# Four conditioned layers: gated MLP, two attention blocks, grid operator

A Trainium2 kernel in Tile, and a series of changes to it. Each change is traced through the code, then its result is given.

The setup part loads weights and builds the conditioning tensors once, using a pool that closes before the main loop. The main loop runs over the batch and steps two generators in turn, `layers_01(b, res)` and `layers_23(b - 1, ...)`, one `yield` at a time, so that two batch elements are in flight. TensorE does the projections, scores, transposes and stencils into the PSUM pools `ps_mm`, `ps_sc` and `ps_tr`, while VectorE and ScalarE evacuate PSUM and, with GpSimd, normalise and apply functions, and SP issues the loads and stores. Attention stores negated scores, takes their minimum, and evaluates exp(min - value) with the row sum accumulated beside it. Tile derives all waits from the tile accesses, and the `bufs` counts of each tag bound how far the two streams can run ahead.

## The inputs

The reference program's inputs, by name, type and shape:

~~~text
x: float32 [32, 256, 256]
condB_t: float32 [32]
itok_B_34_63: int32 [32]
fside_Bx16xSxS_0: float32 [32, 16, 256, 256]
condB_dt: float32 [32]
condB_gatescore: float32 [32]
mask_Bx1xSxS_bk0: bool [32, 1, 256, 256]
L0_cond_W1: float32 [128, 512]
L0_cond_b1: float32 [512]
L0_cond_W2: float32 [512, 512]
L0_cond_b2: float32 [512]
L0_cond_Wsc: float32 [512, 256]
L0_cond_bsc: float32 [256]
L0_cond_Wsh: float32 [512, 256]
L0_cond_bsh: float32 [256]
L0_cond_gamma: float32 [256, 256]
L0_cond_beta: float32 [256, 256]
L0_cond_W_in: float32 [256, 256]
L0_cond_b_in: float32 [256]
L0_cond_W_out: float32 [256, 256]
L0_cond_b_out: float32 [256]
L1_cond_W_ada: float32 [256, 512]
L1_cond_b_ada: float32 [512]
L1_cond_Wq: float32 [256, 256]
L1_cond_bq: float32 [256]
L1_cond_Wk: float32 [256, 256]
L1_cond_bk: float32 [256]
L1_cond_Wv: float32 [256, 256]
L1_cond_bv: float32 [256]
L1_cond_Wo: float32 [256, 256]
L1_cond_bo: float32 [256]
L1_cond_W1: float32 [256, 1024]
L1_cond_b1: float32 [1024]
L1_cond_W2: float32 [1024, 256]
L1_cond_b2: float32 [256]
L1_cond_g2: float32 [256]
L1_cond_beta2: float32 [256]
L2_cond_A_grid: float32 [2, 256, 256]
L2_cond_B_grid: float32 [3, 256, 256]
L3_cond_Wq: float32 [256, 256]
L3_cond_bq: float32 [256]
L3_cond_Wk: float32 [256, 256]
L3_cond_bk: float32 [256]
L3_cond_Wv: float32 [256, 256]
L3_cond_bv: float32 [256]
L3_cond_Wo: float32 [256, 256]
L3_cond_bo: float32 [256]
L3_cond_W1: float32 [256, 1024]
L3_cond_b1: float32 [1024]
L3_cond_W2: float32 [1024, 256]
L3_cond_b2: float32 [256]
L3_cond_gamma1: float32 [256]
L3_cond_beta1: float32 [256]
L3_cond_gamma2: float32 [256]
L3_cond_beta2: float32 [256]
~~~

## The kernel

This version passes the check below.

~~~python
import math
from contextlib import ExitStack
import numpy as np
import concourse.bass as bass
import concourse.tile as tile
from concourse import mybir
from concourse._compat import with_exitstack
from concourse.masks import make_identity
F32 = mybir.dt.float32
I32 = mybir.dt.int32
U8 = mybir.dt.uint8
AF = mybir.ActivationFunctionType
ALU = mybir.AluOpType
AX = mybir.AxisListType
PSUM = bass.MemoryType.PSUM
P = 128
B, S, D, H, HD, FF, E = 32, 256, 256, 16, 16, 1024, 128
C2 = 2
NFC = FF // P
HQ = 4
EPS = 1e-5
BIG = 1e30
MAGIC = 12582912.0
INV_2PI = 1.0 / (2.0 * math.pi)
PI2_1 = 6.28125
PI2_2 = float(np.float32(round((2.0 * math.pi - PI2_1) * 2**22) / 2**22))
PI2_3 = float(np.float32(2.0 * math.pi - PI2_1 - PI2_2))
PI_IN = 3.1415925
_NP_CONSTS = None
def _constants():
    def freqs(half):
        step = np.float32(-math.log(10000.0) / (half - 1))
        return np.exp(np.arange(half, dtype=np.float32) * step).astype(np.float32)
    f0 = freqs(E // 2)
    freq = np.stack([np.concatenate([f0, f0]), freqs(D // 2)], axis=1)
    grad = np.zeros((S, S), np.float32)
    grad2 = np.zeros((S, S), np.float32)
    for i in range(1, S - 1):
        grad[i, i - 1], grad[i, i + 1] = -0.5, 0.5
        grad2[i, i - 1], grad2[i, i], grad2[i, i + 1] = 1.0, -2.0, 1.0
    grad[0, :3] = (-1.5, 2.0, -0.5)
    grad[-1, -3:] = (0.5, -2.0, 1.5)
    grad2[0, :4] = (2.0, -5.0, 4.0, -1.0)
    grad2[-1, -4:] = (-1.0, 4.0, -5.0, 2.0)
    stencil = np.stack([grad.T, grad2.T]).copy()
    edge = np.zeros((3, 2, 4), np.float32)
    edge[0] = [[-3.0, 4.0, -1.0, 0.0], [0.0, 1.0, -4.0, 3.0]]
    edge[1] = -0.5 * edge[0]
    edge[2] = [[1.0, -2.5, 2.0, -0.5], [-0.5, 2.0, -2.5, 1.0]]
    edge = np.broadcast_to(edge.reshape(1, 24), (P, 24))
    odd = (np.arange(P) // HD) % 2
    parity = np.where(np.stack([odd == 0, odd == 1], axis=1), -1.0 / math.sqrt(HD), 0.0).astype(np.float32)
    causal = np.zeros((P, S), np.float32)
    causal[:, P:] = np.where(np.arange(P)[None, :] > np.arange(P)[:, None], BIG, 0.0)
    return {
        "freq": np.ascontiguousarray(freq, np.float32),
        "stencil": stencil,
        "edge": np.ascontiguousarray(edge, np.float32),
        "parity": np.ascontiguousarray(parity, np.float32),
        "causal": causal,
    }
@with_exitstack
def kernel_body(ctx: ExitStack, tc: tile.TileContext, io, out, n_batch=B):
    nc = tc.nc
    pe, dve, act, pool, sync = nc.tensor, nc.vector, nc.scalar, nc.gpsimd, nc.sync
    const = ctx.enter_context(tc.tile_pool(name="const", bufs=1))
    def ctile(name, shape, dtype=F32):
        return const.tile(shape, dtype, tag=name, name=name)
    ident = ctile("ident", [P, P])
    make_identity(nc, ident)
    mean_mat = ctile("mean_mat", [P, P])
    dve.memset(mean_mat, 1.0 / P)
    eps_c = ctile("eps_c", [P, 1])
    dve.memset(eps_c, EPS)
    mhalf = ctile("mhalf", [P, 4])
    dve.memset(mhalf, -0.5)
    causal = ctile("causal", [P, S])
    sync.dma_start(causal, io["c_causal"])
    parity = ctile("parity", [P, 2])
    sync.dma_start(parity, io["c_parity"])
    def rows(ap):
        return ap.rearrange("(c p) n -> p c n", p=P)
    def load_w(name, ap):
        k, n = ap.shape
        t = ctile(name, [P, k // P, n])
        sync.dma_start(t, rows(ap))
        return t
    def load_col(name, ap):
        t = ctile(name, [P, ap.shape[0] // P])
        sync.dma_start(t, ap.rearrange("(c p) -> p c", p=P))
        return t
    def load_row(name, ap, parts=P):
        t = ctile(name, [parts, ap.shape[0]])
        sync.dma_start(t, ap.partition_broadcast(parts))
        return t
    def bcast(ap, n):
        return ap.unsqueeze(1).broadcast_to([ap.shape[0], n, ap.shape[-1]])
    scale_t = ctile("scale_t", [P, C2, B])
    shift_t = ctile("shift_t", [P, C2, B])
    ada = ctile("ada", [B, 2 * D])
    gamma_t = ctile("gamma_t", [P, C2, S])
    beta_t = ctile("beta_t", [P, C2, S])
    g_a0 = ctile("g_a0", [P, C2, D])
    g_b0 = ctile("g_b0", [P, C2, D])
    g_b1 = ctile("g_b1", [P, C2, D])
    g_b2 = ctile("g_b2", [P, C2, D])
    g_cp = ctile("g_cp", [P, C2, D])
    g_cm = ctile("g_cm", [P, C2, D])
    e_dd = ctile("e_dd", [P, C2, 2, 4])
    e_g = ctile("e_g", [P, C2, 2, 4])
    ps_mm = ctx.enter_context(tc.tile_pool(name="ps_mm", bufs=3, space=PSUM))
    ps_sc = ctx.enter_context(tc.tile_pool(name="ps_sc", bufs=3, space=PSUM))
    ps_tr = ctx.enter_context(tc.tile_pool(name="ps_tr", bufs=2, space=PSUM))
    def mm_tile(shape):
        return ps_mm.tile(shape, F32, tag="mm", name="mm")
    def transpose4(src):
        pt = mm_tile([P, C2, S])
        for c in range(C2):
            for d in range(C2):
                pe.transpose(pt[:, d, c * P : (c + 1) * P], src[:, c, d * P : (d + 1) * P], ident)
        return pt
    def edges4(ap):
        return ap.rearrange("p c (n x) -> p c n x", x=4)[:, :, 0 : D // 4 : D // 4 - 1, :]
    def edges1(ap):
        return ap[:, :, 0 : D : D - 1]
    with tc.tile_pool(name="setup", bufs=1) as sp:
        def stile(name, shape, dtype=F32):
            return sp.tile(shape, dtype, tag=name, name=name)
        freq = stile("freq", [P, 2])
        sync.dma_start(freq, io["c_freq"])
        def reduced(x, name):
            r = stile(f"r_{name}", [P, B])
            n = stile(f"n_{name}", [P, B])
            dve.tensor_copy(r, x)
            for i in range(2):
                dve.tensor_scalar(n, r, INV_2PI, None, ALU.mult)
                dve.tensor_scalar(n, n, MAGIC, None, ALU.add)
                dve.tensor_scalar(n, n, MAGIC, None, ALU.subtract)
                for part in (PI2_1, PI2_2, PI2_3):
                    dve.scalar_tensor_tensor(r, n, -part, r, ALU.mult, ALU.add)
            dve.tensor_scalar(r, r, PI_IN, -PI_IN, ALU.min, ALU.max)
            return r
        def cosine(dst, r, name, parts=slice(0, P)):
            a = stile(f"a_{name}", list(r.shape))
            dve.tensor_scalar(a, r, -1.0, None, ALU.mult)
            dve.tensor_tensor(a, a, r, ALU.max)
            dve.tensor_scalar(a, a, -1.0, math.pi / 2, ALU.mult, ALU.add)
            act.activation(dst[parts], a[parts], AF.Sin)
        t_b = stile("t_b", [P, B])
        sync.dma_start(t_b, io["condB_t"].partition_broadcast(P))
        x0 = stile("x0", [P, B])
        dve.tensor_scalar(x0, t_b, 5000.0, freq[:, 0:1], ALU.mult, ALU.mult)
        r0 = reduced(x0, "l0")
        enc = stile("enc", [P, B])
        act.activation(enc[0 : E // 2], r0[0 : E // 2], AF.Sin)
        cosine(enc, r0, "l0", slice(E // 2, E))
        i_b = stile("i_b", [P, B], I32)
        sync.dma_start(i_b, io["itok_B_34_63"].partition_broadcast(P))
        x1f = stile("x1f", [P, B])
        dve.tensor_copy(x1f, i_b)
        dve.tensor_scalar(x1f, x1f, 40.0, freq[:, 1:2], ALU.mult, ALU.mult)
        r1 = reduced(x1f, "l1")
        emb = stile("emb", [P, 2, B])
        act.activation(emb[:, 0, :], r1, AF.Sin)
        cosine(emb[:, 1, :], r1, "l1")
        def silu(dst, z, name):
            zh = stile(f"zh_{name}", list(z.shape))
            th = stile(f"th_{name}", list(z.shape))
            dve.tensor_scalar(zh, z, 0.5, None, ALU.mult)
            act.activation(th, zh, AF.Tanh)
            dve.scalar_tensor_tensor(dst, th, 1.0, zh, ALU.add, ALU.mult)
        w1 = stile("l0w1", [P, 4 * E])
        sync.dma_start(w1, io["L0_cond_W1"])
        w2 = stile("l0w2", [P, 4, 4 * E])
        sync.dma_start(w2, rows(io["L0_cond_W2"]))
        wsc = stile("l0wsc", [P, 4, D])
        sync.dma_start(wsc, rows(io["L0_cond_Wsc"]))
        wsh = stile("l0wsh", [P, 4, D])
        sync.dma_start(wsh, rows(io["L0_cond_Wsh"]))
        cols = {}
        for n in ("b1", "b2", "bsc", "bsh"):
            src = io[f"L0_cond_{n}"]
            cols[n] = stile(f"l0{n}", [P, src.shape[0] // P])
            sync.dma_start(cols[n], src.rearrange("(c p) -> p c", p=P))
        h1 = stile("h1", [P, 4, B])
        h1s = stile("h1s", [P, 4, B])
        h2 = stile("h2", [P, 4, B])
        pm = mm_tile([P, 4, B])
        for m in range(4):
            pe.matmul(pm[:, m, :], lhsT=w1[:, m * P : (m + 1) * P], rhs=enc, start=True, stop=True)
        for m in range(4):
            dve.tensor_scalar(h1[:, m, :], pm[:, m, :], cols["b1"][:, m : m + 1], None, ALU.add)
        silu(h1s, h1, "h1")
        pm = mm_tile([P, 4, B])
        for m in range(4):
            for k in range(4):
                pe.matmul(pm[:, m, :], lhsT=w2[:, k, m * P : (m + 1) * P], rhs=h1s[:, k, :], start=k == 0, stop=k == 3)
        for m in range(4):
            dve.tensor_scalar(h2[:, m, :], pm[:, m, :], cols["b2"][:, m : m + 1], None, ALU.add)
        for w, bias, dst in ((wsc, "bsc", scale_t), (wsh, "bsh", shift_t)):
            pm = mm_tile([P, C2, B])
            for m in range(C2):
                for k in range(4):
                    pe.matmul(pm[:, m, :], lhsT=w[:, k, m * P : (m + 1) * P], rhs=h2[:, k, :], start=k == 0, stop=k == 3)
            for m in range(C2):
                dve.tensor_scalar(dst[:, m, :], pm[:, m, :], cols[bias][:, m : m + 1], 0.5, ALU.add, ALU.mult)
        embs = stile("embs", [P, 2, B])
        silu(embs, emb, "emb")
        w_ada = stile("w_ada", [P, C2, 2 * D])
        sync.dma_start(w_ada, rows(io["L1_cond_W_ada"]))
        b_ada = stile("b_ada", [B, 2 * D])
        sync.dma_start(b_ada, io["L1_cond_b_ada"].partition_broadcast(B))
        pm = mm_tile([B, 2 * D])
        for k in range(C2):
            pe.matmul(pm, lhsT=embs[:, k, :], rhs=w_ada[:, k, :], start=k == 0, stop=k == C2 - 1)
        dve.tensor_tensor(ada, pm, b_ada, ALU.add)
        dve.tensor_scalar(ada[:, 0:D], ada[:, 0:D], 1.0, None, ALU.add)
        for n, dst in (("gamma", gamma_t), ("beta", beta_t)):
            t = stile(f"l0{n}", [P, C2, D])
            sync.dma_start(t, rows(io[f"L0_cond_{n}"]))
            dve.tensor_copy(dst, transpose4(t))
        edge = stile("edge", [P, 3, 2, 4])
        sync.dma_start(edge, io["c_edge"].rearrange("p (k e x) -> p k e x", k=3, e=2))
        a1 = stile("a1", [P, C2, D])
        sync.dma_start(g_a0, rows(io["L2_cond_A_grid"][0]))
        sync.dma_start(a1, rows(io["L2_cond_A_grid"][1]))
        sync.dma_start(g_b0, rows(io["L2_cond_B_grid"][0]))
        sync.dma_start(g_b1, rows(io["L2_cond_B_grid"][1]))
        sync.dma_start(g_b2, rows(io["L2_cond_B_grid"][2]))
        dve.tensor_scalar(g_b0, g_b0, 0.5, None, ALU.mult)
        dve.tensor_scalar(g_b2, g_b2, 0.5, None, ALU.mult)
        dve.tensor_tensor(g_cp, g_b1, a1, ALU.subtract)
        dve.tensor_scalar(g_cp, g_cp, 0.5, None, ALU.mult)
        dve.tensor_tensor(g_cm, g_b1, a1, ALU.add)
        dve.tensor_scalar(g_cm, g_cm, 0.5, None, ALU.mult)
        e_t = stile("e_t", [P, C2, 2, 4])
        for c in range(C2):
            dve.tensor_tensor(e_g[:, c], edges4(g_b2)[:, c], edge[:, 0], ALU.mult)
            dve.tensor_tensor(e_t[:, c], edges4(a1)[:, c], edge[:, 1], ALU.mult)
            dve.tensor_tensor(e_dd[:, c], edges4(g_b1)[:, c], edge[:, 2], ALU.mult)
        dve.tensor_tensor(e_dd, e_dd, e_t, ALU.add)
    stencil = ctile("stencil", [P, 2, C2, S])
    sync.dma_start(stencil, io["c_stencil"].rearrange("g (c p) s -> p g c s", p=P))
    dt_b = load_row("dt_b", io["condB_dt"])
    gate_b = load_row("gate_b", io["condB_gatescore"])
    l0_win = load_w("l0_win", io["L0_cond_W_in"])
    l0_wout = load_w("l0_wout", io["L0_cond_W_out"])
    l0_bin = load_col("l0_bin", io["L0_cond_b_in"])
    l0_bout = load_row("l0_bout", io["L0_cond_b_out"])
    class Block:
        pass
    def load_block(n, g2, beta2):
        w = Block()
        src = lambda k: io[f"{n}_cond_{k}"]
        w.wq, w.bq = load_w(f"{n}wq", src("Wq")), load_col(f"{n}bq", src("bq"))
        w.wk, w.bk = load_w(f"{n}wk", src("Wk")), load_col(f"{n}bk", src("bk"))
        w.wv, w.bv = load_w(f"{n}wv", src("Wv")), load_row(f"{n}bv", src("bv"))
        w.wo, w.bo = load_w(f"{n}wo", src("Wo")), load_row(f"{n}bo", src("bo"))
        w.w1, w.b1 = load_w(f"{n}w1", src("W1")), load_col(f"{n}b1", src("b1"))
        w.w2, w.b2 = load_w(f"{n}w2", src("W2")), load_row(f"{n}b2", src("b2"))
        w.g2, w.beta2 = load_col(f"{n}g2", src(g2)), load_col(f"{n}beta2", src(beta2))
        w.v = ctile(f"{n}v", [P, C2, H, 2 * HD])
        dve.memset(w.v, 0.0)
        return w
    l1 = load_block("L1", "g2", "beta2")
    l1_b1h = ctile("l1_b1h", [P, NFC])
    dve.tensor_scalar(l1_b1h, l1.b1, 0.851, None, ALU.mult)
    l3 = load_block("L3", "gamma2", "beta2")
    l3_g1 = load_col("l3_g1", io["L3_cond_gamma1"])
    l3_beta1 = load_col("l3_beta1", io["L3_cond_beta1"])
    sb = ctx.enter_context(tc.tile_pool(name="sb", bufs=2))
    def rstd_of(var, n):
        r = sb.tile([P, n], F32, tag="rstd", name="rstd", bufs=4)
        pool.tensor_scalar(r, var, EPS, 1.0, ALU.add, ALU.mult)
        pool.tensor_tensor(r, r, mhalf[:, 0:n], ALU.pow)
        return r
    def token_norm(x, tag="t2", bufs=3):
        st = sb.tile([P, C2, 6], F32, tag="st", name="st", bufs=4)
        mv = sb.tile([P, C2, 2], F32, tag="mv", name="mv", bufs=4)
        for c in range(C2):
            dve.bn_stats(st[:, c, :], x[:, c, :])
            dve.bn_aggr(mv[:, c, :], st[:, c, :])
        r = rstd_of(mv[:, :, 1], C2)
        xn = sb.tile([P, C2, D], F32, tag=tag, name=tag, bufs=bufs)
        for c in range(C2):
            dve.tensor_scalar(xn[:, c, :], x[:, c, :], mv[:, c, 0:1], r[:, c : c + 1], ALU.subtract, ALU.mult)
        return xn
    def block_stats(x):
        st = sb.tile([P, 6], F32, tag="st0", name="st0")
        mv = sb.tile([P, 2], F32, tag="mv0", name="mv0")
        dve.bn_stats(st, x.rearrange("p c n -> p (c n)"))
        dve.bn_aggr(mv, st)
        pm = mm_tile([P, 1])
        pe.matmul(pm, lhsT=mean_mat, rhs=mv[:, 0:1], start=True, stop=True)
        mean = sb.tile([P, 1], F32, tag="mean0", name="mean0")
        dve.tensor_copy(mean, pm)
        dev = sb.tile([P, 1], F32, tag="dev0", name="dev0")
        dve.tensor_scalar(dev, mv[:, 0:1], mean, None, ALU.subtract)
        dve.tensor_scalar(dev, dev, dev, mv[:, 1:2], ALU.mult, ALU.add)
        pm = mm_tile([P, 1])
        pe.matmul(pm, lhsT=mean_mat, rhs=dev, start=True, stop=True)
        var = sb.tile([P, 1], F32, tag="var0", name="var0")
        dve.tensor_copy(var, pm)
        return mean, rstd_of(var, 1)
    def scaled_silu(y, x, mean, rstd, b):
        dve.tensor_scalar(y, x, mean, rstd, ALU.subtract, ALU.mult)
        dve.tensor_tensor(y, y, gamma_t, ALU.mult)
        dve.tensor_tensor(y, y, beta_t, ALU.add)
        for c in range(C2):
            dve.tensor_scalar(
                y[:, c, :], y[:, c, :], scale_t[:, c, b : b + 1], shift_t[:, c, b : b + 1], ALU.mult, ALU.add
            )
        th = sb.tile([P, C2, S], F32, tag="th0", name="th0", bufs=1)
        act.activation(th, y, AF.Tanh)
        dve.scalar_tensor_tensor(th, th, 1.0, y, ALU.add, ALU.mult)
        return th
    def square(w, x, n=C2):
        pm = mm_tile([P, C2, S])
        for m in range(C2):
            for k in range(n):
                pe.matmul(pm[:, m, :], lhsT=w[:, k, m * P : (m + 1) * P], rhs=x[:, k, :], start=k == 0, stop=k == n - 1)
        return pm
    def attention(n, w, h_t, get_in1, causal_keys):
        pm = square(w.wq, h_t)
        nq = []
        for par in range(2):
            t = sb.tile([P, C2, S], F32, tag=f"nq{par}", name=f"nq{par}")
            for g in range(C2):
                dve.tensor_scalar(
                    t[:, g, :], pm[:, g, :], w.bq[:, g : g + 1], parity[:, par : par + 1], ALU.add, ALU.mult
                )
            nq.append(t)
        pm = square(w.wk, h_t)
        k_t = sb.tile([P, C2, S], F32, tag="k_t", name="k_t")
        for g in range(C2):
            act.activation(k_t[:, g, :], pm[:, g, :], AF.Identity, bias=w.bk[:, g : g + 1])
        pm = square(h_t, w.wv)
        for par in range(2):
            for c in range(C2):
                heads = lambda a: a.rearrange("p (s two i) -> p s two i", two=2, i=HD)[:, :, par, :]
                dst = w.v[:, c].rearrange("p (s two) x -> p s two x", two=2)[:, :, par, par * HD : (par + 1) * HD]
                dve.tensor_tensor(dst, heads(pm[:, c, :]), heads(w.bv), ALU.add)
        yield
        ctx_t = sb.tile([P, C2, S], F32, tag="t2", name="ctx_t", bufs=3)
        pc = None
        for q in range(H // HQ):
            pt = sb.tile([P, HQ, 2, S], F32, tag="pt", name="pt")
            for pair in range(q * HQ // 2, (q + 1) * HQ // 2):
                g, r = pair // 4, slice(pair % 4 * 32, pair % 4 * 32 + 32)
                in1 = get_in1(pair)
                mn = sb.tile([P, 2, 2], F32, tag="mn", name="mn", bufs=4)
                sm = sb.tile([P, 2, 2], F32, tag="sm", name="sm", bufs=4)
                prs = []
                for par in range(2):
                    pr = sb.tile([P, 2, S], F32, tag=f"pr{n}", name="pr", bufs=3)
                    prs.append(pr)
                    sc = ps_sc.tile([P, 2, S], F32, tag="sc", name="sc")
                    for c in range(2):
                        nk = (c + 1) * P if causal_keys else S
                        pe.matmul(
                            sc[:, c, 0:nk], lhsT=nq[par][r, g, c * P : (c + 1) * P], rhs=k_t[r, g, 0:nk],
                            start=True, stop=True,
                        )
                        dve.tensor_tensor_reduce(
                            out=pr[:, c, 0:nk], in0=sc[:, c, 0:nk], in1=in1(par, c, nk), scale=1.0, scalar=3.0e38,
                            op0=ALU.add, op1=ALU.min, accum_out=mn[:, par, c : c + 1],
                        )
                        act.activation(
                            pr[:, c, 0:nk], pr[:, c, 0:nk], AF.Exp, bias=mn[:, par, c : c + 1], scale=-1.0,
                            accum_out=sm[:, par, c : c + 1],
                        )
                    yield
                rs = sb.tile([P, 2, 2], F32, tag="rs", name="rs", bufs=4)
                dve.reciprocal(rs, sm)
                for par in range(2):
                    pr, j = prs[par], 2 * pair + par - q * HQ
                    tr = ps_tr.tile([P, 2, S], F32, tag="tr", name="tr")
                    for c in range(2):
                        nk = (c + 1) * P if causal_keys else S
                        pool.tensor_scalar(pr[:, c, 0:nk], pr[:, c, 0:nk], rs[:, par, c : c + 1], 1.0, ALU.mult, ALU.mult)
                        for k in range(nk // P):
                            pe.transpose(tr[:, k, c * P : (c + 1) * P], pr[:, c, k * P : (k + 1) * P], ident)
                    src, dst = tr.rearrange("p k s -> p (k s)"), pt[:, j].rearrange("p k s -> p (k s)")
                    for lo, hi in ((0, S), (S + P, 2 * S)) if causal_keys else ((0, 2 * S),):
                        if par:
                            act.copy(dst[:, lo:hi], src[:, lo:hi])
                        else:
                            dve.tensor_copy(dst[:, lo:hi], src[:, lo:hi])
                yield
            g = q // 2
            if q % 2 == 0:
                pc = mm_tile([P, S])
            for par in range(2):
                for k in range(2):
                    for jj in range(HQ // 2):
                        j = 2 * jj + par
                        slot = (q % 2) * 2 + jj
                        lo = k * P if causal_keys else 0
                        pe.matmul(
                            pc[slot * 32 : slot * 32 + 32, lo:S], lhsT=w.v[:, k, q * HQ + j, :], rhs=pt[:, j, k, lo:S],
                            start=par == 0 and k == 0, stop=par == 1 and k == 1,
                        )
            if q % 2 == 1:
                act.copy(ctx_t[:, g, :], pc)
            yield
        return ctx_t
    def add_row(dst, x, row):
        for c in range(C2):
            pool.tensor_tensor(dst[:, c, :], x[:, c, :], row, ALU.add)
    def ff_input(xn, gain, bias):
        pm = transpose4(xn)
        t = sb.tile([P, C2, S], F32, tag="h_t", name="h_t")
        for c in range(C2):
            dve.tensor_scalar(t[:, c, :], pm[:, c, :], gain[:, c : c + 1], bias[:, c : c + 1], ALU.mult, ALU.add)
        return t
    def feed_forward(w, h_t, gelu):
        hid = sb.tile([P, NFC, S], F32, tag="hid", name="hid")
        for f in range(NFC // 2):
            pm = mm_tile([P, 2, S])
            for i in range(2):
                for k in range(C2):
                    m = 2 * f + i
                    pe.matmul(pm[:, i, :], lhsT=w.w1[:, k, m * P : (m + 1) * P], rhs=h_t[:, k, :], start=k == 0, stop=k == 1)
            for i in range(2):
                gelu(hid[:, 2 * f + i, :], pm[:, i, :], 2 * f + i)
            yield
        pm = mm_tile([P, C2, D])
        for c in range(C2):
            for k in range(NFC):
                pe.matmul(pm[:, c, :], lhsT=hid[:, k, c * P : (c + 1) * P], rhs=w.w2[:, k, :], start=k == 0, stop=k == NFC - 1)
            yield
        return pm
    def gelu_sigmoid(dst, z, m):
        t = sb.tile([P, S], F32, tag="gt", name="gt", bufs=3)
        act.activation(t, z, AF.Tanh, bias=l1_b1h[:, m : m + 1], scale=0.851)
        pool.tensor_scalar(t, t, 0.5, 0.5, ALU.mult, ALU.add)
        dve.scalar_tensor_tensor(dst, z, l1.b1[:, m : m + 1], t, ALU.add, ALU.mult)
    def gelu_exact(dst, z, m):
        act.activation(dst, z, AF.Gelu, bias=l3.b1[:, m : m + 1])
    def layers_01(b, res):
        x = sb.tile([P, C2, D], F32, tag="x", name="x")
        sync.dma_start(x, rows(io["x"][b]))
        mask = sb.tile([P, C2, S], U8, tag="mask", name="mask")
        sync.dma_start(mask, rows(io["mask_Bx1xSxS_bk0"][b]))
        mask_f = sb.tile([P, C2, S], F32, tag="mask_f", name="mask_f", bufs=1)
        pool.tensor_copy(mask_f, mask)
        pool.tensor_scalar(mask_f, mask_f, BIG, 0.0, ALU.mult, ALU.add)
        mean, rstd = block_stats(x)
        pm = transpose4(x)
        y = sb.tile([P, C2, S], F32, tag="y0", name="y0")
        z = scaled_silu(y, pm, mean, rstd, b)
        yield
        pm = square(l0_win, z)
        o = sb.tile([P, C2, S], F32, tag="y0", name="o0")
        for c in range(C2):
            act.activation(o[:, c, :], pm[:, c, :], AF.Identity, bias=l0_bin[:, c : c + 1])
        mean, rstd = block_stats(o)
        z = scaled_silu(o, o, mean, rstd, b)
        yield
        add_row(x, x, l0_bout)
        pm = square(z, l0_wout)
        dve.tensor_tensor(x, pm, x, ALU.add)
        yield
        xm = token_norm(x, "xm", 2)
        pm = mm_tile([P, 2 * D])
        pe.matmul(pm, lhsT=ident[0:B, b : b + 1].broadcast_to([B, P]), rhs=ada, start=True, stop=True)
        dve.tensor_tensor(xm, xm, bcast(pm[:, 0:D], C2), ALU.mult)
        dve.tensor_tensor(xm, xm, bcast(pm[:, D : 2 * D], C2), ALU.add)
        pm = transpose4(xm)
        h_t = sb.tile([P, C2, S], F32, tag="h_t", name="h_t")
        act.copy(h_t, pm)
        add_row(xm, xm, l1.bo)
        yield
        def in1_of(pair):
            nb = sb.tile([P, 2, 2, S], F32, tag="nb", name="nb", bufs=3)
            for c in range(C2):
                sync.dma_start(
                    nb[:, :, c, :],
                    io["fside_Bx16xSxS_0"][b, 2 * pair : 2 * pair + 2, c * P : (c + 1) * P, :].rearrange("h p k -> p h k"),
                )
            for j in range(2):
                pool.tensor_tensor(nb[:, j], mask_f, nb[:, j], ALU.subtract)
            return lambda j, c, nk: nb[:, j, c, 0:nk]
        ctx_t = yield from attention(1, l1, h_t, in1_of, False)
        pm = square(ctx_t, l1.wo)
        dve.tensor_tensor(xm, pm, xm, ALU.add)
        yield
        h_t = ff_input(token_norm(xm), l1.g2, l1.beta2)
        add_row(xm, xm, l1.b2)
        yield
        pm = yield from feed_forward(l1, h_t, gelu_sigmoid)
        dve.tensor_tensor(xm, pm, xm, ALU.add)
        res[b] = xm
    def layers_23(b, f):
        def prod(g, tag, eng):
            t = sb.tile([P, C2, D], F32, tag="l2", name=tag, bufs=5)
            eng.tensor_tensor(t, f, g, ALU.mult)
            return t
        n = D - 1
        a0 = prod(g_a0, "a0f", pool)
        b0 = prod(g_b0, "b0f", pool)
        b2 = prod(g_b2, "b2f", dve)
        small = sb.tile([P, C2, 2, 4], F32, tag="small", name="small")
        gd = sb.tile([P, C2, D], F32, tag="l2", name="gd", bufs=5)
        dve.tensor_tensor(gd[:, :, 1:n], b2[:, :, 2:D], b2[:, :, 0 : n - 1], ALU.subtract)
        dve.tensor_tensor(small, edges4(f), e_g, ALU.mult)
        dve.tensor_reduce(edges1(gd), small, AX.X, ALU.add)
        dve.tensor_tensor(gd, gd, a0, ALU.subtract)
        pm = mm_tile([P, C2, D])
        for m in range(C2):
            for i, u in enumerate((gd, b0)):
                for k in range(C2):
                    pe.matmul(
                        pm[:, m, :], lhsT=stencil[:, i, k, m * P : (m + 1) * P], rhs=u[:, k, :],
                        start=i == 0 and k == 0, stop=i == 1 and k == C2 - 1,
                    )
        yield
        cp = prod(g_cp, "cpf", pool)
        cm = prod(g_cm, "cmf", pool)
        b1 = prod(g_b1, "b1f", dve)
        dd = sb.tile([P, C2, D], F32, tag="l2", name="dd", bufs=5)
        dve.tensor_tensor(dd[:, :, 1:n], cp[:, :, 2:D], cm[:, :, 0 : n - 1], ALU.add)
        dve.tensor_tensor(dd[:, :, 1:n], dd[:, :, 1:n], b1[:, :, 1:n], ALU.subtract)
        small = sb.tile([P, C2, 2, 4], F32, tag="small", name="small")
        dve.tensor_tensor(small, edges4(f), e_dd, ALU.mult)
        dve.tensor_reduce(edges1(dd), small, AX.X, ALU.add)
        dve.tensor_tensor(dd, pm, dd, ALU.add)
        x = sb.tile([P, C2, D], F32, tag="x3", name="x3")
        dve.scalar_tensor_tensor(x, dd, dt_b[:, b : b + 1], f, ALU.mult, ALU.add)
        dve.tensor_scalar(x, x, 0.0, None, ALU.max)
        yield
        h_t = ff_input(token_norm(x), l3_g1, l3_beta1)
        d = sb.tile([P, C2, D], F32, tag="d3", name="d3", bufs=1)
        add_row(d, x, l3.bo)
        yield
        def in1_of(pair):
            return lambda j, c, nk: causal[:, S - nk : S]
        ctx_t = yield from attention(3, l3, h_t, in1_of, True)
        pm = square(ctx_t, l3.wo)
        dve.tensor_tensor(d, pm, d, ALU.add)
        yield
        h_t = ff_input(token_norm(d), l3.g2, l3.beta2)
        add_row(d, d, l3.b2)
        pool.tensor_tensor(d, d, x, ALU.subtract)
        yield
        pm = yield from feed_forward(l3, h_t, gelu_exact)
        dve.tensor_tensor(d, pm, d, ALU.add)
        dve.scalar_tensor_tensor(d, d, gate_b[:, b : b + 1], x, ALU.mult, ALU.add)
        sync.dma_start(rows(out[b]), d)
    res = {}
    for b in range(n_batch + 1):
        streams = []
        if b < n_batch:
            streams.append(layers_01(b, res))
        if b > 0:
            streams.append(layers_23(b - 1, res.pop(b - 1)))
        while streams:
            for s in list(streams):
                if next(s, streams) is streams:
                    streams.remove(s)
_OUTS = [((B, S, D), "float32")]
def kernel(**inputs):
    import concourse.bacc as _bacc
    import concourse.tile as _tile
    from concourse import mybir as _mybir
    from concourse.bass_utils import run_bass_kernel_spmd as _run
    nc = _bacc.Bacc("TRN2", target_bir_lowering=False, num_devices=1)
    feed = {}
    for name, a in inputs.items():
        a = np.ascontiguousarray(a)
        if a.dtype == np.bool_:
            a = a.view(np.uint8).reshape(B, S, S)
        feed[name] = a
    for name, a in _constants().items():
        feed[f"c_{name}"] = a
    arrays, io = {}, {}
    for name, a in feed.items():
        arrays[f"in_{name}_dram"] = a
        io[name] = nc.dram_tensor(f"in_{name}_dram", a.shape, _mybir.dt.from_np(a.dtype), kind="ExternalInput").ap()
    outs = []
    for i, (shape, dtype) in enumerate(_OUTS):
        dt = _mybir.dt.from_np(np.dtype(dtype))
        outs.append(nc.dram_tensor(f"out_{i}_dram", shape, dt, kind="ExternalOutput").ap())
    with _tile.TileContext(nc) as tc:
        kernel_body(tc, io, outs[0])
    r = _run(nc, [arrays], core_ids=[0])
    return r.results[0]["out_0_dram"]
~~~

## The check

Each version is built for the chip and then run in the instruction-level simulator with its race detector on. The run must end, and the outputs must be finite and agree with the reference within bounds. A version can fail by a data race (a PSUM bank conflict among them), a semaphore race, a deadlock, NaN or inf, wrong values, a read of memory that it has not written, or a refusal by the build. The simulator fills memory that was never written with NaN and refuses most reads of bytes that still belong to an earlier tile. Tile gives a tile its slot at its first write; tiles of one tag take their slots in the order in which the code first writes them, while other ready work may be reordered; a deadlock over slots is found when the kernel is built.

## Change 1, to the kernel above

~~~diff
--- before.py
+++ after.py
@@ -49,14 +49,14 @@
     edge[2] = [[1.0, -2.5, 2.0, -0.5], [-0.5, 2.0, -2.5, 1.0]]
     edge = np.broadcast_to(edge.reshape(1, 24), (P, 24))
     odd = (np.arange(P) // HD) % 2
-    parity = np.where(np.stack([odd == 0, odd == 1], axis=1), -1.0 / math.sqrt(HD), 0.0).astype(np.float32)
+    parity = np.stack([odd == 0, odd == 1], axis=1).astype(np.float32)
     causal = np.zeros((P, S), np.float32)
     causal[:, P:] = np.where(np.arange(P)[None, :] > np.arange(P)[:, None], BIG, 0.0)
     return {
         "freq": np.ascontiguousarray(freq, np.float32),
         "stencil": stencil,
         "edge": np.ascontiguousarray(edge, np.float32),
-        "parity": np.ascontiguousarray(parity, np.float32),
+        "parity": np.ascontiguousarray(parity),
         "causal": causal,
     }
 @with_exitstack
~~~

The change makes the two columns of `parity` hold 1 and 0 where they held `-1.0 / math.sqrt(HD)` and 0. Two things are to be checked: whether the scores in `sc` reach the `ALU.min` reduction and `AF.Exp` with `scale=-1.0` carrying the required sign and scale, and whether each `nq` tile is still zero on the rows of the other head of its pair.

Each `nq` row is written as `pm` plus `w.bq`, times `parity[:, par : par + 1]`. With HD of 16 the kept rows were multiplied by -0.25 and are now multiplied by 1, so the matmul leaves q·k in `sc` where it left -q·k/4. The reduction adds `in1` and puts the minimum in `mn`. The Trainium skill's ScalarE page gives an ACTIVATE as `func(scale * in + bias)`, so `AF.Exp` yields exp(mn - pr).

That is a softmax of the scores only if `pr` holds them negated. Now, bias and mask aside, the key with the smallest q·k gets the largest share, and the q·k logit is -4 times the intended one. In `layers_01` the bias in `nb` keeps its sign, so the two terms oppose each other. Masked keys still carry `BIG` and get weight 0 in any row with an unmasked key.

The columns of `parity` are `odd == 0` and `odd == 1` cast to 1.0 and 0.0. The other head's rows are still multiplied by 0, so heads stay separate, but both attention layers weight keys wrongly and `out` is wrong.

Verdict: it gives wrong values.

Result: the version gave wrong values.

~~~text
output 0 (32, 256, 256): relative error 4.622e-01 (under 2e-2 is asked for); farthest at (29, 132, 164): 2.1201372146606445 for -0.6129337549209595
~~~

## Change 2, to the kernel above

~~~diff
--- before.py
+++ after.py
@@ -320,7 +320,7 @@
             for k in range(n):
                 pe.matmul(pm[:, m, :], lhsT=w[:, k, m * P : (m + 1) * P], rhs=x[:, k, :], start=k == 0, stop=k == n - 1)
         return pm
-    def attention(n, w, h_t, get_in1, causal_keys):
+    def attention(w, h_t, get_in1, causal_keys):
         pm = square(w.wq, h_t)
         nq = []
         for par in range(2):
@@ -481,7 +481,7 @@
             for j in range(2):
                 pool.tensor_tensor(nb[:, j], mask_f, nb[:, j], ALU.subtract)
             return lambda j, c, nk: nb[:, j, c, 0:nk]
-        ctx_t = yield from attention(1, l1, h_t, in1_of, False)
+        ctx_t = yield from attention(l1, h_t, in1_of, False)
         pm = square(ctx_t, l1.wo)
         dve.tensor_tensor(xm, pm, xm, ALU.add)
         yield
@@ -535,7 +535,7 @@
         yield
         def in1_of(pair):
             return lambda j, c, nk: causal[:, S - nk : S]
-        ctx_t = yield from attention(3, l3, h_t, in1_of, True)
+        ctx_t = yield from attention(l3, h_t, in1_of, True)
         pm = square(ctx_t, l3.wo)
         dve.tensor_tensor(d, pm, d, ALU.add)
         yield
~~~

The change removes the parameter `n` from `attention` and the matching argument from its two calls. Two things are to be checked: whether the `n` in `tag=f"pr{n}"` resolves to a defined value when the generator runs, and whether the slots behind the resulting tag, at `bufs=3`, suffice for the `pr` tiles of `layers_01` and `layers_23` in the order of their first writes.

`attention` is nested in `kernel_body`, so its free name `n` is looked up there. `kernel_body` binds `n` in `for n in ("b1", "b2", "bsc", "bsh")` and last in `for n, dst in (("gamma", gamma_t), ("beta", beta_t))`, before any generator is stepped. Both calls therefore use the tag `prbeta`, with the same shape and `bufs=3`.

A pair writes its two `pr` tiles in two steps; in a third it forms `rs` and transposes both. `layers_23` writes its first in its fifth step, `layers_01` in its sixth, and each round steps `layers_01` first. With u for `layers_23` and v for `layers_01`, first writes run u0, v0, u1, v1, then the next pairs.

When v1 waits, u0, v0 and u1 hold the slots. Both halves of u's `sm` can be written, so u's reciprocal and transposes proceed and free two slots; v1 takes one and pair v finishes. Two streams leave at most two half-written pairs, so among three holders one always belongs to a full pair, which drains without another `pr` slot.

Verdict: it passes the check.

Result: the version passed the check.

## Change 3, on top of change 2

~~~diff
--- before.py
+++ after.py
@@ -344,49 +344,56 @@
         ctx_t = sb.tile([P, C2, S], F32, tag="t2", name="ctx_t", bufs=3)
         pc = None
         for q in range(H // HQ):
+            mn = sb.tile([P, HQ, 2], F32, tag="mn", name="mn", bufs=4)
+            sm = sb.tile([P, HQ, 2], F32, tag="sm", name="sm", bufs=4)
+            prs = []
+            for j in range(HQ):
+                h = q * HQ + j
+                if h % 2 == 0:
+                    in1 = get_in1(h // 2)
+                g, slot, par = h // 8, (h % 8) // 2, h % 2
+                r = slice(slot * 32, slot * 32 + 32)
+                pr = sb.tile([P, 2, S], F32, tag="pr", name="pr", bufs=6)
+                prs.append(pr)
+                sc = ps_sc.tile([P, 2, S], F32, tag="sc", name="sc")
+                for c in range(2):
+                    nk = (c + 1) * P if causal_keys else S
+                    pe.matmul(
+                        sc[:, c, 0:nk], lhsT=nq[par][r, g, c * P : (c + 1) * P], rhs=k_t[r, g, 0:nk], start=True, stop=True
+                    )
+                    dve.tensor_tensor_reduce(
+                        out=pr[:, c, 0:nk], in0=sc[:, c, 0:nk], in1=in1(h % 2, c, nk), scale=1.0, scalar=3.0e38,
+                        op0=ALU.add, op1=ALU.min, accum_out=mn[:, j, c : c + 1],
+                    )
+                    act.activation(
+                        pr[:, c, 0:nk], pr[:, c, 0:nk], AF.Exp, bias=mn[:, j, c : c + 1], scale=-1.0,
+                        accum_out=sm[:, j, c : c + 1],
+                    )
+                yield
+            rs = sb.tile([P, HQ, 2], F32, tag="rs", name="rs", bufs=4)
+            dve.reciprocal(rs, sm)
             pt = sb.tile([P, HQ, 2, S], F32, tag="pt", name="pt")
-            for pair in range(q * HQ // 2, (q + 1) * HQ // 2):
-                g, r = pair // 4, slice(pair % 4 * 32, pair % 4 * 32 + 32)
-                in1 = get_in1(pair)
-                mn = sb.tile([P, 2, 2], F32, tag="mn", name="mn", bufs=4)
-                sm = sb.tile([P, 2, 2], F32, tag="sm", name="sm", bufs=4)
-                prs = []
-                for par in range(2):
-                    pr = sb.tile([P, 2, S], F32, tag=f"pr{n}", name="pr", bufs=3)
-                    prs.append(pr)
-                    sc = ps_sc.tile([P, 2, S], F32, tag="sc", name="sc")
-                    for c in range(2):
-                        nk = (c + 1) * P if causal_keys else S
-                        pe.matmul(
-                            sc[:, c, 0:nk], lhsT=nq[par][r, g, c * P : (c + 1) * P], rhs=k_t[r, g, 0:nk],
-                            start=True, stop=True,
-                        )
-                        dve.tensor_tensor_reduce(
-                            out=pr[:, c, 0:nk], in0=sc[:, c, 0:nk], in1=in1(par, c, nk), scale=1.0, scalar=3.0e38,
-                            op0=ALU.add, op1=ALU.min, accum_out=mn[:, par, c : c + 1],
-                        )
-                        act.activation(
-                            pr[:, c, 0:nk], pr[:, c, 0:nk], AF.Exp, bias=mn[:, par, c : c + 1], scale=-1.0,
-                            accum_out=sm[:, par, c : c + 1],
-                        )
+            for j in range(HQ):
+                pr = prs[j]
+                tr = ps_tr.tile([P, 2, S], F32, tag="tr", name="tr")
+                for c in range(2):
+                    nk = (c + 1) * P if causal_keys else S
+                    pool.tensor_scalar(pr[:, c, 0:nk], pr[:, c, 0:nk], rs[:, j, c : c + 1], 1.0, ALU.mult, ALU.mult)
+                    for k in range(nk // P):
+                        pe.transpose(tr[:, k, c * P : (c + 1) * P], pr[:, c, k * P : (k + 1) * P], ident)
+                if causal_keys:
+                    src, dst = tr.rearrange("p k s -> p (k s)"), pt[:, j].rearrange("p k s -> p (k s)")
+                    parts = ((0, S), (S + P, 2 * S))
+                else:
+                    src, dst = tr.rearrange("p k s -> p (k s)"), pt[:, j].rearrange("p k s -> p (k s)")
+                    parts = ((0, 2 * S),)
+                for lo, hi in parts:
+                    if j % 2:
+                        act.copy(dst[:, lo:hi], src[:, lo:hi])
+                    else:
+                        dve.tensor_copy(dst[:, lo:hi], src[:, lo:hi])
+                if j % 2:
                     yield
-                rs = sb.tile([P, 2, 2], F32, tag="rs", name="rs", bufs=4)
-                dve.reciprocal(rs, sm)
-                for par in range(2):
-                    pr, j = prs[par], 2 * pair + par - q * HQ
-                    tr = ps_tr.tile([P, 2, S], F32, tag="tr", name="tr")
-                    for c in range(2):
-                        nk = (c + 1) * P if causal_keys else S
-                        pool.tensor_scalar(pr[:, c, 0:nk], pr[:, c, 0:nk], rs[:, par, c : c + 1], 1.0, ALU.mult, ALU.mult)
-                        for k in range(nk // P):
-                            pe.transpose(tr[:, k, c * P : (c + 1) * P], pr[:, c, k * P : (k + 1) * P], ident)
-                    src, dst = tr.rearrange("p k s -> p (k s)"), pt[:, j].rearrange("p k s -> p (k s)")
-                    for lo, hi in ((0, S), (S + P, 2 * S)) if causal_keys else ((0, 2 * S),):
-                        if par:
-                            act.copy(dst[:, lo:hi], src[:, lo:hi])
-                        else:
-                            dve.tensor_copy(dst[:, lo:hi], src[:, lo:hi])
-                yield
             g = q // 2
             if q % 2 == 0:
                 pc = mm_tile([P, S])
~~~

The change computes scores for all four heads of a `q` group before normalizing and transposing any, with `pr` tiles under one tag at `bufs=6`. Two things are to be checked: whether six slots suffice for the `pr` tiles that both interleaved `attention` generators hold in first-write order, and whether `j`, `h`, `slot` and `par` select matching entries of `nq`, `k_t`, `in1`, `mn`, `sm` and `rs`.

A `pr` tile gets its slot at the first `dve.tensor_tensor_reduce` into it and gives it back only after the `pool.tensor_scalar` by `rs` and the transposes. `dve.reciprocal(rs, sm)` reads all four heads of `sm`, so no tile of a group is released until the fourth head's `AF.Exp` has run.

At b = 0 one stream needs four slots of six. At b = 1 `layers_23` writes its head 0 in its fifth step, `layers_01` in its sixth, and each round steps `layers_01` first. With u for `layers_23` and v for `layers_01`, first writes run u0, v0, u1, v1, u2, v2, u3, v3. The first six fill the tag, three apiece. Then u3 waits for a slot, u0 to u2 wait for u3's sum, and v0 to v2 wait for v3, which is queued behind u3. No slot comes free.

The indices agree: `h // 8`, `(h % 8) // 2` and `h % 2` select group, rows and `nq`, `in1` is renewed at each even `h`, and `mn`, `sm` and `rs` share `j`. The slots alone stop the build.

Verdict: it deadlocks.

Result: the version deadlocked.

~~~text
DeadlockException: Deadlock detected!
Tile mask_4151 (needed by I-4152, InstDMACopy from kernel.py::451) is waiting for a slot of tag 'mask' (without tag= or offset=, a tile's tag is its name) of pool 'sb' (bufs=2); all of that tag's slots are held by mask_2021, mask_3086.
Tile mask_f_2023 (needed by I-2024, InstTensorCopy from kernel.py::453) is waiting for a slot of tag 'mask_f' (without tag= or offset=, a tile's tag is its name) of pool 'sb' (bufs=1); all of that tag's slots are held by mask_f_958.
Tile x_4149 (needed by I-4150, InstDMACopy from kernel.py::449) is waiting for a slot of tag 'x' (without tag= or offset=, a tile's tag is its name) of pool 'sb' (bufs=2); all of that tag's slots are held by x_2019, x_3084.
[cut]
~~~
